# A change to a kernel

A Trainium2 kernel in raw Bass. Each change is traced through the code before it is run; then its result is given, and at the end why.

## The inputs

From the reference program:

~~~python
kernel_name = 'mk_conv_seq_d1_conv_nchw256_r2_e01132'
_drawn_inputs = setup_inputs
def setup_inputs(seed: int=0):
    np.random.seed(seed)
    _w = jnp.asarray
    def _rec_inputs():
        import jax
        import jax.numpy as jnp
        _gk = jax.random.key(seed)
        x = 7.22e-05 + 1 * jax.random.normal(jax.random.fold_in(_gk, 1), (8, 128, 32, 32), jnp.float32)
        return x
    x = _rec_inputs()
    def _L0_conv_setup():
        import jax, jax.numpy as jnp
        import numpy as np
        B, C, CI, H, W = (8, 128, 64, 32, 32)
        key = jax.random.key(seed)
        ks = jax.random.split(key, 8)
        s = 0.05
        return {'x': jax.random.normal(ks[0], (B, C, H, W), dtype=jnp.float32), 'Wq': jax.random.normal(ks[1], (CI, C), dtype=jnp.float32) * s, 'bq': jax.random.normal(ks[2], (CI,), dtype=jnp.float32) * s, 'Wk': jax.random.normal(ks[3], (CI, C), dtype=jnp.float32) * s, 'bk': jax.random.normal(ks[4], (CI,), dtype=jnp.float32) * s, 'Wv': jax.random.normal(ks[5], (C, C), dtype=jnp.float32) * s, 'bv': jax.random.normal(ks[6], (C,), dtype=jnp.float32) * s, 'gamma': jnp.zeros((1,), dtype=jnp.float32) + 0.5}
    _L0_conv_all = _L0_conv_setup()
    _L0_conv_in = {k: v for k, v in _L0_conv_all.items() if k in ('Wq', 'bq', 'Wk', 'bk', 'Wv', 'bv', 'gamma')}
    del _L0_conv_all
    return {'x': x, 'L0_conv_Wq': _L0_conv_in['Wq'], 'L0_conv_bq': _L0_conv_in['bq'], 'L0_conv_Wk': _L0_conv_in['Wk'], 'L0_conv_bk': _L0_conv_in['bk'], 'L0_conv_Wv': _L0_conv_in['Wv'], 'L0_conv_bv': _L0_conv_in['bv'], 'L0_conv_gamma': _L0_conv_in['gamma']}
def setup_inputs(seed=0):
    import zlib
    import numpy as np
    out = dict(_drawn_inputs(seed))
    spreads = {}
    factors = {'L0_conv_bq': 4.162, 'L0_conv_bk': 8.0}
    for name, (base, spread) in spreads.items():
        noise = np.random.default_rng([zlib.crc32(name.encode()), seed]).standard_normal(out[name].shape)
        drawn = base * np.exp(spread * noise) if base else spread * noise
        out[name] = jnp.asarray(drawn.astype(out[name].dtype))
    for name, factor in factors.items():
        out[name] = (out[name] * factor).astype(out[name].dtype)
    return out
~~~

## The kernel

This version passes the check below. Parts that the changes do not touch are left out, as marked.

~~~python
from contextlib import ExitStack
import concourse.bass as bass
import concourse.mybir as mybir
BATCHES = 8
CHANNELS = 128
HEAD = 64
PIXELS = 32 * 32
TILE = 128
CHUNK = 512
HALVES = PIXELS // CHUNK
TILES = PIXELS // TILE
CHUNK_TILES = CHUNK // TILE
HALF_TILES = CHUNK_TILES // 2
STEPS = HALVES * TILES
ALL_STEPS = BATCHES * STEPS
CHUNKS = BATCHES * HALVES
MAXES = 2 * CHUNK_TILES
VCOLS = 2 * CHANNELS + 2
AHEAD = 2
LAG = 2
RING = 8
IMAGES = 4
IDENTITY_MADE = 2
SETUP_MADE = 15
WARM_UP = (14, 4, 6)
FIRST = ["k0", "q0", "k1", "q1"]
FIRST_LO = ["k0", "k1"]
DVE_LOW = (0, 4, 8, 13, 15)
ALL_ON_POOL = 8
BURST = 4
SPREAD_MX, SPREAD_REST = 4, 2
def max_jobs(s):
    if s < 4:
        return [(1, 2 * s), (1, 2 * s + 1)]
    if s < 12:
        return [(2, 2 * (s - 7)), (2, 2 * (s - 7) + 1)] if 7 <= s < 11 else []
    chunk = (s + 12) // TILES
    return [(chunk, (s + 12) % TILES)] if chunk < CHUNKS else []
def side_jobs(s):
    b, k = divmod(s, STEPS)
    jobs = []
    if k == 1 and b > 0:
        jobs.append(("v", b, 1))
    if k == 4:
        jobs.append(("mt", 2 * b + 1, 0))
    if k == 6 and b > 0:
        jobs.append(("out", 2 * b - 1, 0))
    if k in (7, 11) and b + 2 < BATCHES:
        jobs.append(("qk", b + 2, (7, 11).index(k)))
    if k == 9 and b + 1 < BATCHES:
        jobs.append(("v", b + 1, 0))
    if k == 12 and b + 1 < BATCHES:
        jobs.append(("mt", 2 * b + 2, 0))
    if k == 14:
        jobs.append(("out", 2 * b, 0))
    return jobs
WORK_ORDER = [job for s in range(ALL_STEPS)
              for job in [("mx", c, i) for c, i in max_jobs(s)] + side_jobs(s)]
PLACE = {job: n for n, job in enumerate(WORK_ORDER)}
def bank_of(job):
    return PLACE[job] % 2
def job_before(job):
    n = PLACE[job] - 2
    return WORK_ORDER[n] if n >= 0 else None
def low_on_dve(s):
    return s >= ALL_ON_POOL and s % STEPS in DVE_LOW
def low_count(s):
    return sum(low_on_dve(i) == low_on_dve(s) for i in range(s + 1))
def max_count(chunk, i):
    return MAXES * chunk + i + 1
def half_count(n, h):
    return HALVES * (n - 1) + h + 1
def loads(n, each=1):
    return 16 * each * ((n + 1) // 2 if n % 2 else n // 2)
def wait(engine, semaphore, count):
    if count > 0:
        engine.wait_ge(semaphore, count)
def attention_program(nc, x, Wq, bq, Wk, bk, Wv, bv, gamma, out):
# ... lines 79 to 81 left out
    ALU = mybir.AluOpType
    ACT = mybir.ActivationFunctionType
    AX = mybir.AxisListType
    x_dram = x.rearrange("b c h w -> b c (h w)")
    out_dram = out.rearrange("b c h w -> b c (h w)")
    with ExitStack() as ctx:
        def sbuf(name, shape, dtype):
            return ctx.enter_context(nc.sbuf_tensor(name, shape, dtype))
        def psum(name, shape, dtype):
            return ctx.enter_context(nc.psum_tensor(name, shape, dtype))
        def sem(name):
            return ctx.enter_context(nc.semaphore(name))
        identity = sbuf("identity", [128, 128], fp32)
        identity_r = sbuf("identity_r", [128, 128], fp32r)
        w_qk = sbuf("w_qk", [2 * HEAD, CHANNELS], fp32)
        w_v = sbuf("w_v", [CHANNELS, CHANNELS], fp32)
# ... lines 98 to 100 left out
        w_v_t = sbuf("w_v_t", [CHANNELS, CHANNELS], fp32)
# ... lines 102 to 104 left out
        b_kk = sbuf("b_kk", [2 * HEAD, 1], fp32)
        b_qq = sbuf("b_qq", [2 * HEAD, 1], fp32)
        exp_of_identity = sbuf("exp_of_identity", [128, 1], fp32)
        b_v = sbuf("b_v", [CHANNELS, 1], fp32)
        gamma_col = sbuf("gamma_col", [128, 1], fp32)
        gamma_bv = sbuf("gamma_bv", [128, 1], fp32)
        x_sb = sbuf("x_sb", [CHANNELS, IMAGES, PIXELS], fp32)
        x_hi = sbuf("x_hi", [CHANNELS, PIXELS], fp32r)
        x_lo = sbuf("x_lo", [CHANNELS, PIXELS], fp32r)
        q_first = sbuf("q_first", [HEAD, HALVES, CHUNK], fp32)
        v_first = sbuf("v_first", [TILE, HALVES, CHUNK_TILES, CHANNELS], fp32)
        qk_hi = sbuf("qk_hi", [2 * HEAD, PIXELS], fp32r)
        qk_lo = sbuf("qk_lo", [2 * HEAD, PIXELS], fp32r)
        q_hihi = [sbuf(f"q_hihi{p}", [128, PIXELS], fp32r) for p in range(2)]
        k_hilo = [sbuf(f"k_hilo{p}", [128, PIXELS], fp32r) for p in range(2)]
        q_lomax = [sbuf(f"q_lomax{p}", [128, PIXELS], fp32r) for p in range(2)]
        k_hione = [sbuf(f"k_hione{p}", [128, PIXELS], fp32r) for p in range(2)]
        values = [sbuf(f"values{p}", [TILE, TILES, VCOLS], fp32r) for p in range(2)]
        values_b = [sbuf(f"values_b{p}", [TILE, TILES, CHANNELS + 2], bf16) for p in range(2)]
        neg_max = sbuf("neg_max", [TILE, 2, TILES], fp32)
        neg_max_r = sbuf("neg_max_r", [TILE, TILES], fp32r)
        weight = sbuf("weight", [TILE, RING, CHUNK], fp32)
        weight_hi = sbuf("weight_hi", [TILE, RING, CHUNK], fp32r)
        weight_lo = sbuf("weight_lo", [TILE, RING, CHUNK], bf16)
        low_sum = sbuf("low_sum", [TILE, CHUNK_TILES, CHANNELS + 1], fp32)
        total = sbuf("total", [TILE, CHUNK_TILES, CHANNELS + 1], fp32)
        one_over = sbuf("one_over", [TILE, CHUNK_TILES], fp32)
        scaled = sbuf("scaled", [TILE, CHUNK_TILES, CHANNELS], fp32)
        y_sb = sbuf("y_sb", [CHANNELS, HALVES, CHUNK], fp32)
        scores = psum("scores", [TILE, 2, CHUNK], fp32)
        sums = psum("sums", [TILE, CHUNK_TILES, CHUNK], fp32)
        work = psum("work", [128, 2 * CHUNK], fp32)
        w_qk_loaded = sem("w_qk_loaded")
        biases_loaded = sem("biases_loaded")
        rest_loaded = sem("rest_loaded")
        first_x_loaded = [sem(f"first_x_loaded{h}") for h in range(HALVES)]
        x_loaded = [sem(f"x_loaded{i}") for i in range(IMAGES)]
        spread_mx = [sem(f"spread_mx{p}") for p in range(2)]
        spread_rest = [sem(f"spread_rest{p}") for p in range(2)]
        last_stored = sem("last_stored")
        y_stored = [sem(f"y_stored{h}") for h in range(HALVES)]
        pool_setup = sem("pool_setup")
        first_q_lo_done = sem("first_q_lo_done")
        w_split = sem("w_split")
        x_lo_done = sem("x_lo_done")
        first_v_lo_done = sem("first_v_lo_done")
        values_b_done = sem("values_b_done")
        weight_lo_pool_done = sem("weight_lo_pool_done")
        scaled_done = sem("scaled_done")
        w_turned = sem("w_turned")
# ... lines 155 to 161 left out
        burst_done = sem("burst_done")
        sums_done = sem("sums_done")
        out_turned = sem("out_turned")
        first_hi_done = sem("first_hi_done")
        first_ones_done = sem("first_ones_done")
        first_q_done = sem("first_q_done")
        first_v_done = sem("first_v_done")
        w_v_ready = sem("w_v_ready")
        x_hi_done = sem("x_hi_done")
        qk_hi_done = sem("qk_hi_done")
        v_hi_done = sem("v_hi_done")
        weight_hi_done = sem("weight_hi_done")
        low_sum_done = sem("low_sum_done")
# ... lines 175 to 177 left out
        first_lo_done = sem("first_lo_done")
        qk_lo_done = sem("qk_lo_done")
        v_lo_done = sem("v_lo_done")
        neg_max_done = sem("neg_max_done")
        neg_max_r_done = sem("neg_max_r_done")
        weight_lo_done = sem("weight_lo_done")
        sums_freed = sem("sums_freed")
        one_over_done = sem("one_over_done")
        y_done = sem("y_done")
        last_scaled = sem("last_scaled")
        block = ctx.enter_context(nc.Block())
        def bank(i):
            return work[:, i * CHUNK:(i + 1) * CHUNK]
        def chunk(h):
            return slice(h * CHUNK, (h + 1) * CHUNK)
        def tile(t):
            return slice(t * TILE, (t + 1) * TILE)
        def tiles_of_half(half):
            return range(half * HALF_TILES, (half + 1) * HALF_TILES)
        def tiles_slice(half):
            return slice(half * HALF_TILES, (half + 1) * HALF_TILES)
        def half_columns(half):
            return slice(half * HALF_TILES * TILE, (half + 1) * HALF_TILES * TILE)
        def quarter(half):
            return slice(half * CHUNK_TILES, (half + 1) * CHUNK_TILES)
        def image(n):
            return x_sb[:, n % IMAGES]
        def by_tiles(place):
            return place.rearrange("p (t c) -> p t c", c=CHANNELS)
        def wait_x(engine, n):
            if n > 0:
                engine.wait_ge(x_loaded[n % IMAGES], 16 * (n // IMAGES + (n % IMAGES > 0)))
            else:
                for h in range(HALVES):
                    engine.wait_ge(first_x_loaded[h], 16)
        def wait_low(engine, s):
            engine.wait_ge(weight_lo_done if low_on_dve(s) else weight_lo_pool_done, low_count(s))
        def wait_lo_summed(engine, s):
            if s >= 0 and s % TILES >= TILES - BURST:
                engine.wait_ge(sums_done, 2 * (s // TILES + 1))
            elif s >= 0:
                engine.wait_ge(burst_done, s // TILES + 1)
        @block.sync
        def _(sp):
            def load_x(n):
                sp.dma_start(image(n), x_dram[n]).then_inc(x_loaded[n % IMAGES], 16)
            def spread(n):
                p = n % 2
                sp.wait_ge(qk_hi_done, half_count(n, HALVES - 1))
                wait(sp, scores_done, STEPS * (n - 1))
                sp.dma_start(k_hilo[p][0:HEAD, :].bitcast(fp32), qk_hi[HEAD:2 * HEAD, :].bitcast(fp32)).then_inc(spread_mx[p], 16)
                sp.dma_start(q_hihi[p][0:HEAD, :].bitcast(fp32), qk_hi[0:HEAD, :].bitcast(fp32)).then_inc(spread_mx[p], 16)
                sp.dma_start(q_hihi[p][HEAD:2 * HEAD, :].bitcast(fp32), qk_hi[0:HEAD, :].bitcast(fp32)).then_inc(spread_mx[p], 16)
                sp.wait_ge(qk_lo_done, half_count(n, HALVES - 1))
                sp.dma_start(k_hilo[p][HEAD:2 * HEAD, :].bitcast(fp32), qk_lo[HEAD:2 * HEAD, :].bitcast(fp32)).then_inc(spread_mx[p], 16)
                sp.dma_start(q_lomax[p][0:HEAD, :].bitcast(fp32), qk_lo[0:HEAD, :].bitcast(fp32)).then_inc(spread_rest[p], 16)
                sp.dma_start(k_hione[p][0:HEAD, :].bitcast(fp32), qk_hi[HEAD:2 * HEAD, :].bitcast(fp32)).then_inc(spread_rest[p], 16)
            def store_y(c):
                sp.wait_ge(y_done, c + 1)
                sp.dma_start(out_dram[c // HALVES][:, chunk(c % HALVES)], y_sb[:, c % HALVES]).then_inc(y_stored[c % HALVES], 16)
            sp.dma_start(w_qk[HEAD:2 * HEAD, :], Wk).then_inc(w_qk_loaded, 16)
            sp.dma_start(x_sb[:, 0, chunk(0)], x_dram[0][:, chunk(0)]).then_inc(first_x_loaded[0], 16)
            for half in range(2):
                sp.dma_start(b_qq[half * HEAD:(half + 1) * HEAD, :],
                             bq.rearrange("(p a) -> p a", a=1)).then_inc(biases_loaded, 16)
            sp.dma_start(x_sb[:, 0, chunk(1)], x_dram[0][:, chunk(1)]).then_inc(first_x_loaded[1], 16)
            sp.dma_start(w_v[:, :], Wv).then_inc(rest_loaded, 16)
            sp.dma_start(b_v[:, :], bv.rearrange("(p a) -> p a", a=1)).then_inc(rest_loaded, 16)
            sp.dma_start(gamma_col[:, :], gamma.rearrange("(p a) -> p a", a=1).broadcast_to([128, 1])).then_inc(rest_loaded, 16)
            for n in range(1, IMAGES):
                load_x(n)
            spread(1)
            for b in range(BATCHES):
                if b > 0:
                    store_y(2 * b - 1)
                    if b + IMAGES - 1 < BATCHES:
                        load_x(b + IMAGES - 1)
                if b + 2 < BATCHES:
                    spread(b + 2)
                store_y(2 * b)
            for half in range(2):
                cols = half_columns(half)
                sp.wait_ge(y_done, CHUNKS + half)
                sp.dma_start(out_dram[BATCHES - 1][:, chunk(1)][:, cols], y_sb[:, 1, cols]).then_inc(last_stored, 16)
            sp.wait_ge(y_stored[0], 16 * BATCHES)
            sp.wait_ge(y_stored[1], 16 * (BATCHES - 1))
            sp.wait_ge(last_stored, 16 * 2)
        @block.gpsimd
        def _(pool):
            pool.memset(identity[:, :], 0.0).then_inc(pool_setup, 1)
            pool.wait_ge(pool_setup, 1)
            pool.affine_select(out=identity[:, :], in_=identity[:, :], compare_op=ALU.not_equal, fill=1.0,
                               base=0, pattern=[[-1, 128]], channel_multiplier=1).then_inc(pool_setup, 1)
            pool.wait_ge(pool_setup, IDENTITY_MADE)
            pool.tensor_scalar(identity_r[:, :], identity[:, :], 0.0, 1.0, ALU.add, ALU.mult).then_inc(pool_setup, 1)
            pool.memset(low_sum[:, :, CHANNELS:CHANNELS + 1], 0.0).then_inc(pool_setup, 1)
            made = IDENTITY_MADE + 2
            for p in range(2):
# ... lines 276 to 278 left out
                pool.wait_ge(pool_setup, made + 2)
                pool.memset(q_lomax[p][HEAD:128, :].bitcast(fp32), 0.0).then_inc(pool_setup, 1)
                pool.memset(k_hione[p][HEAD:128, :].bitcast(fp32), 0.0).then_inc(pool_setup, 1)
                pool.wait_ge(pool_setup, made + 4)
                pool.memset(k_hione[p][HEAD:HEAD + 1, :].bitcast(fp32), 1.0).then_inc(pool_setup, 1)
                made += 5
            for h in range(HALVES):
                pool.wait_ge(first_hi_done, FIRST.index(f"q{h}") + 1)
                pool.wait_ge(first_q_done, h + 1)
                pool.tensor_tensor(q_lomax[0][0:HEAD, chunk(h)], q_first[:, h], q_hihi[0][0:HEAD, chunk(h)],
                                   ALU.subtract).then_inc(first_q_lo_done, 1)
            pool.wait_ge(pool_setup, made)
            pool.wait_ge(rest_loaded, 3 * 16)
            pool.tensor_scalar(gamma_bv[:, :], b_v[:, :], gamma_col[:, :], 1.0, ALU.mult, ALU.mult).then_inc(pool_setup, 1)
            pool.wait_ge(pool_setup, SETUP_MADE)
            def rest_of_x(n, h):
                pool.wait_ge(x_hi_done, half_count(n - 1, h))
                if n > 2:
                    pool.wait_ge(qk_done, half_count(n - 1, h))
                pool.tensor_tensor(x_lo[:, chunk(h)], image(n)[:, chunk(h)], x_hi[:, chunk(h)],
                                   ALU.subtract).then_inc(x_lo_done, 1)
            def first_v_rest(half):
                pool.wait_ge(first_v_done, half + 1)
                pool.wait_ge(v_hi_done, half + 1)
                pool.tensor_tensor(values[0][:, quarter(half), 0:CHANNELS], v_first[:, half],
                                   values[0][:, quarter(half), CHANNELS:2 * CHANNELS], ALU.subtract).then_inc(first_v_lo_done, 1)
            def short_values(n, half):
                pool.wait_ge(v_hi_done, HALVES * n + half + 1)
                pool.tensor_scalar(values_b[n % 2][:, quarter(half), 0:CHANNELS],
                                   values[n % 2][:, quarter(half), CHANNELS:2 * CHANNELS].bitcast(fp32), 0.0, 1.0,
                                   ALU.add, ALU.mult).then_inc(values_b_done, 1)
            def low_weights(s):
                pool.wait_ge(weight_hi_done, s + 1)
                wait_lo_summed(pool, s - RING)
                r = s % RING
                pool.tensor_tensor(weight_lo[:, r], weight[:, r], weight_hi[:, r], ALU.subtract).then_inc(weight_lo_pool_done, 1)
            def scale(c):
                pool.wait_ge(one_over_done, c + 1)
                wait(pool, out_turned, c)
                by = one_over[:, :].rearrange("p (t a) -> p t a", a=1).broadcast_to([TILE, CHUNK_TILES, CHANNELS])
                pool.tensor_tensor(scaled[:, :], total[:, :, 0:CHANNELS], by, ALU.mult).then_inc(scaled_done, 1)
            for half in range(HALVES):
                first_v_rest(half)
                short_values(0, half)
            low_weights(0)
            pool.wait_ge(w_ready, 3)
            pool.tensor_scalar(w_qk_hi[:, :], w_qk_t[:, :], 0.0, 1.0, ALU.add, ALU.mult).then_inc(w_split, 1)
            pool.wait_ge(w_split, 1)
            pool.tensor_tensor(w_qk_lo[:, :], w_qk_t[:, :], w_qk_hi[:, :], ALU.subtract).then_inc(w_split, 1)
            for s in range(ALL_STEPS):
                b, k = divmod(s, STEPS)
# ... lines 330 to 342 left out
        def _(pe):
            def wait_read_out(job):
                name, n, i = job
                if name == "mx":
                    pe.wait_ge(neg_max_done, max_count(n, i))
                elif name == "qk":
                    pe.wait_ge(qk_lo_done, half_count(n, i))
                elif name == "v":
                    pe.wait_ge(v_lo_done, half_count(n, i))
                elif name == "mt":
                    pe.wait_ge(max_rows_done, n + 1)
                elif name == "out":
                    pe.wait_ge(y_done, n + 1)
            def take_bank(job):
                held = job_before(job)
                if held is None:
                    pe.wait_ge(first_q_done, bank_of(job) + 1)
                else:
                    wait_read_out(held)
                return bank(bank_of(job))
            def project_qk(n, h, place):
                if n == 1:
                    wait_x(pe, n)
                    last = pe.matmul(place, w_qk_t[:, :], image(n)[:, chunk(h)], start=True, stop=True)
                else:
                    pe.wait_ge(w_split, 2)
                    pe.wait_ge(x_lo_done, half_count(n - 1, h))
                    pe.matmul(place, w_qk_hi[:, :], x_hi[:, chunk(h)], start=True, stop=False)
                    pe.matmul(place, w_qk_lo[:, :], x_hi[:, chunk(h)], start=False, stop=False)
                    last = pe.matmul(place, w_qk_hi[:, :], x_lo[:, chunk(h)], start=False, stop=True)
                last.then_inc(qk_done, 1)
            def project_v(n, half, place):
                for t in range(CHUNK_TILES):
                    last = pe.matmul(place[:, tile(t)], image(n)[:, tile(half * CHUNK_TILES + t)], w_v_t[:, :],
                                     start=True, stop=True)
                last.then_inc(v_done, 1)
            def max_scores(n, t, h, place):
                p = n % 2
                pe.matmul(place, q_hihi[p][:, tile(t)], k_hilo[p][:, chunk(h)], start=True, stop=True).then_inc(mx_done, 1)
            def turn_max(c, place):
                for t in range(CHUNK_TILES):
                    at = (c % HALVES) * CHUNK_TILES + t
                    last = pe.transpose(place[0:1, tile(t)].bitcast(fp32r), neg_max_r[:, at:at + 1], identity_r[:, :])
                last.then_inc(mt_done, 1)
            def turn_out(its, place):
                for it in its:
                    last = pe.transpose(place[:, tile(it)], scaled[:, it], identity[:, :])
                last.then_inc(out_turned, 1)
            def do_max(c, i):
                n, h = divmod(c, HALVES)
                if n > 0 and h == 0 and i == 0:
                    pe.wait_ge(spread_mx[n % 2], loads(n, SPREAD_MX))
                max_scores(n, h * CHUNK_TILES + i // 2, i % 2, take_bank(("mx", c, i)))
            def do_job(job):
                name, n, i = job
                place = take_bank(job)
                if name == "qk":
                    project_qk(n, i, place)
                elif name == "v":
                    wait_x(pe, n)
                    project_v(n, i, place)
                elif name == "mt":
                    pe.wait_ge(neg_max_r_done, n + 1)
                    turn_max(n, place)
                elif name == "out":
                    pe.wait_ge(scaled_done, n + 1)
                    turn_out(range(CHUNK_TILES), place)
            def score_tile(s):
                b, k = divmod(s, STEPS)
                h, j, p = k // TILES, k % TILES, b % 2
                if j == 0:
                    pe.wait_ge(max_rows_done, HALVES * b + h + 1)
                if k == 0 and b > 0:
                    pe.wait_ge(spread_rest[p], loads(b, SPREAD_REST))
                wait(pe, weight_hi_done, s - 1)
                pe.matmul(scores[:, s % 2], k_hilo[p][:, tile(j)], q_hihi[p][:, chunk(h)], start=True, stop=False)
                pe.matmul(scores[:, s % 2], k_hione[p][:, tile(j)], q_lomax[p][:, chunk(h)],
                          start=False, stop=True).then_inc(scores_done, 1)
            def sums_hi(s):
# ... lines 422 to 431 left out
                for it in range(CHUNK_TILES):
                    if j == 0 and it % HALF_TILES == 0:
                        wait(pe, sums_freed, 2 * (c - 1) + it // HALF_TILES + 1)
                    last = pe.matmul(sums[:, it, 0:VCOLS], weight_hi[:, r, tile(it)], values[p][:, j],
                                     start=(j == 0), stop=False)
                last.then_inc(hi_step, 1)
            def sums_lo(s):
# ... lines 439 to 441 left out
                if h == 0:
                    pe.wait_ge(values_b_done, HALVES * b + (k % TILES) // CHUNK_TILES + 1)
                for i in steps:
                    wait_low(pe, i)
                def lo(it, i):
                    j = i % TILES
                    return pe.matmul(sums[:, it, CHANNELS:VCOLS], weight_lo[:, i % RING, tile(it)],
                                     values_b[p][:, j], start=False, stop=(j == TILES - 1))
                for half in range(2):
# ... lines 451 to 453 left out
                    if s % TILES == TILES - 1:
                        last.then_inc(sums_done, 1)
                    elif half == 1:
                        last.then_inc(burst_done, 1)
            def keep_busy(turns, place):
                for _ in range(turns):
                    pe.transpose(place[:, 0:128], identity[:, :], identity[:, :])
            pe.wait_ge(pool_setup, IDENTITY_MADE)
            keep_busy(WARM_UP[0], sums[:, 0])
            pe.wait_ge(w_qk_loaded, 2 * 16)
            pe.transpose(bank(0)[:, 0:128], w_qk[:, :], identity[:, :]).then_inc(w_turned, 1)
            keep_busy(WARM_UP[1], sums[:, 0])
            def project_first(name):
                h = int(name[1])
                place = scores[:, h] if name[0] == "k" else bank(h)
                pe.wait_ge(first_x_loaded[h], 16)
                pe.matmul(place, (w_kk_t if name[0] == "k" else w_qq_t)[:, :].rearrange("c a m -> c (a m)"),
                          x_sb[:, 0, chunk(h)], start=True, stop=True).then_inc(first_done, 1)
            for name in FIRST[:3]:
                pe.wait_ge(w_ready, 1 if name[0] == "k" else 3)
                project_first(name)
            pe.wait_ge(first_hi_done, FIRST.index("q0") + 1)
            pe.wait_ge(first_lo_done, FIRST_LO.index("k0") + 1)
            for t in range(CHUNK_TILES):
                max_scores(0, t, 0, sums[:, t])
            project_first(FIRST[3])
            pe.wait_ge(first_ones_done, HALVES)
            pe.wait_ge(rest_loaded, 3 * 16)
            pe.transpose(scores[:, 0, 0:128], w_v[:, :], identity[:, :]).then_inc(w_turned, 1)
            pe.wait_ge(first_lo_done, FIRST_LO.index("k1") + 1)
            for t in range(CHUNK_TILES):
                pe.wait_ge(neg_max_done, t + 1)
                max_scores(0, t, 1, sums[:, t])
                if t % HALF_TILES == HALF_TILES - 1:
                    pe.wait_ge(w_v_ready, 1)
                    project_v(0, t // HALF_TILES, scores[:, t // HALF_TILES])
            for h in range(HALVES):
                pe.wait_ge(neg_max_done, CHUNK_TILES + h + 1)
                project_qk(1, h, sums[:, h])
            pe.wait_ge(neg_max_r_done, 1)
            pe.wait_ge(pool_setup, SETUP_MADE)
            turn_max(0, sums[:, 2])
            keep_busy(WARM_UP[2], sums[:, 3])
            pe.wait_ge(first_q_lo_done, HALVES)
            pe.wait_ge(first_hi_done, len(FIRST))
            for s in range(AHEAD):
                pe.wait_ge(first_v_done, s + 1)
                score_tile(s)
            for s in range(ALL_STEPS + LAG):
                if s + AHEAD < ALL_STEPS:
                    score_tile(s + AHEAD)
# ... lines 505 to 517 left out
            for half in range(2):
                pe.wait_ge(last_scaled, half + 1)
                turn_out(tiles_of_half(half), scores[:, half])
        @block.scalar
        def _(act):
            act.dma_start(w_qk[0:HEAD, :], Wq).then_inc(w_qk_loaded, 16)
            for half in range(2):
                act.dma_start(b_kk[half * HEAD:(half + 1) * HEAD, :],
                              bk.rearrange("(p a) -> p a", a=1)).then_inc(biases_loaded, 16)
            act.wait_ge(pool_setup, IDENTITY_MADE)
            act.activation(exp_of_identity[:, :], identity[:, 0:1], ACT.Exp)
            def round_qk(n, h, place):
                act.wait_ge(qk_done, half_count(n, h))
                if h == 0 and n > 1:
                    act.wait_ge(spread_rest[(n - 1) % 2], loads(n - 1, SPREAD_REST))
                    act.wait_ge(spread_mx[(n - 1) % 2], loads(n - 1, SPREAD_MX))
                act.activation(qk_hi[:, chunk(h)], place, ACT.Identity, bias=b_qk[:, :]).then_inc(qk_hi_done, 1)
            def round_x(n, h):
                wait_x(act, n)
                if n > 2:
                    act.wait_ge(qk_done, half_count(n - 1, h))
                act.activation(x_hi[:, chunk(h)], image(n)[:, chunk(h)], ACT.Copy).then_inc(x_hi_done, 1)
            def round_v(n, half, place):
                act.wait_ge(v_done, HALVES * n + half + 1)
                act.activation(values[n % 2][:, quarter(half), CHANNELS:2 * CHANNELS], by_tiles(place),
                               ACT.Copy).then_inc(v_hi_done, 1)
            def write_max_rows(c, place):
                n, h = divmod(c, HALVES)
                act.wait_ge(mt_done, c + 1)
                act.activation(q_lomax[n % 2][HEAD:HEAD + 1, chunk(h)], place[0:1, :], ACT.Copy).then_inc(max_rows_done, 1)
            def do_job(job):
                name, n, i = job
                if name == "qk":
                    round_qk(n, i, bank(bank_of(job)))
                elif name == "v":
                    round_v(n, i, bank(bank_of(job)))
                elif name == "mt":
                    write_max_rows(n, bank(bank_of(job)))
            def exponentials(s):
                r = s % RING
                act.wait_ge(scores_done, s + 1)
                if s >= RING:
                    wait_low(act, s - RING)
                act.activation(weight[:, r], scores[:, s % 2], ACT.Exp)
                wait(act, hi_step, s - RING + 1)
                act.activation(weight_hi[:, r], scores[:, s % 2], ACT.Exp).then_inc(weight_hi_done, 1)
            def take_low_sum(c, half):
                act.wait_ge(sums_done, 2 * c + half + 1)
                wait(act, sums_freed, 2 * (c - 1) + half + 1)
                act.activation(low_sum[:, tiles_slice(half), 0:CHANNELS], sums[:, tiles_slice(half), 0:CHANNELS],
                               ACT.Copy).then_inc(low_sum_done, 1)
            act.wait_ge(biases_loaded, 4 * 16)
            for i, name in enumerate(FIRST):
                h = int(name[1])
                act.wait_ge(first_done, i + 1)
                if name[0] == "k":
                    act.activation(k_hilo[0][:, chunk(h)], scores[:, h], ACT.Identity, bias=b_kk[:, :]).then_inc(first_hi_done, 1)
                else:
                    act.activation(q_hihi[0][:, chunk(h)], bank(h), ACT.Identity, bias=b_qq[:, :]).then_inc(first_hi_done, 1)
                    act.activation(q_first[:, h], bank(h)[0:HEAD, :], ACT.Identity, bias=b_qq[0:HEAD, :]).then_inc(first_q_done, 1)
                if name == "k1":
                    for i in range(HALVES):
                        act.activation(k_hione[0][0:HEAD, chunk(i)], scores[0:HEAD, i], ACT.Identity,
                                       bias=b_kk[0:HEAD, :]).then_inc(first_ones_done, 1)
            act.wait_ge(w_turned, 2)
            act.activation(w_v_t[:, :], scores[:, 0, 0:128], ACT.Copy, scale=gamma_col[:, :]).then_inc(w_v_ready, 1)
            for half in range(HALVES):
                round_v(0, half, scores[:, half])
                act.activation(v_first[:, half], by_tiles(scores[:, half]), ACT.Copy).then_inc(first_v_done, 1)
            act.wait_ge(pool_setup, SETUP_MADE)
            write_max_rows(0, sums[:, 2])
            for s in range(AHEAD):
                round_qk(1, s, sums[:, s])
                exponentials(s)
            for s in range(ALL_STEPS):
                b, k = divmod(s, STEPS)
                if s + AHEAD < ALL_STEPS:
                    exponentials(s + AHEAD)
                if s >= LAG and (s - LAG) % TILES == TILES - 1:
                    for half in range(2):
                        take_low_sum((s - LAG) // TILES, half)
                for job in side_jobs(s):
                    do_job(job)
                if k in (3, 5) and b + 2 < BATCHES:
                    round_x(b + 2, (3, 5).index(k))
            for half in range(2):
                take_low_sum(CHUNKS - 1, half)
        @block.vector
        def _(dve):
            def rest_of_qk(n, h, place):
                dve.wait_ge(qk_hi_done, half_count(n, h))
                dve.scalar_tensor_tensor(qk_lo[:, chunk(h)], place, b_qk[:, :], qk_hi[:, chunk(h)],
                                         ALU.add, ALU.subtract).then_inc(qk_lo_done, 1)
            def rest_of_v(n, half, place):
                dve.wait_ge(v_hi_done, HALVES * n + half + 1)
                dve.tensor_tensor(values[n % 2][:, quarter(half), 0:CHANNELS], by_tiles(place),
                                  values[n % 2][:, quarter(half), CHANNELS:2 * CHANNELS], ALU.subtract).then_inc(v_lo_done, 1)
            def maximum(t, h, place):
                dve.reduce_max(neg_max[:, h, t:t + 1], place, AX.X, negate=True).then_inc(neg_max_done, 1)
            def round_max(c):
                cols = quarter(c % HALVES)
                dve.wait_ge(neg_max_done, MAXES * (c + 1))
                wait(dve, mt_done, c - 1)
                dve.tensor_tensor(neg_max_r[:, cols], neg_max[:, 0, cols], neg_max[:, 1, cols],
                                  ALU.min).then_inc(neg_max_r_done, 1)
            def finish(c, place):
                n, h = divmod(c, HALVES)
                dve.wait_ge(out_turned, c + 1)
                dve.wait_ge(pool_setup, SETUP_MADE)
                wait(dve, y_stored[h], 16 * n)
                dve.scalar_tensor_tensor(y_sb[:, h], place, gamma_bv[:, :], image(n)[:, chunk(h)],
                                         ALU.add, ALU.add).then_inc(y_done, 1)
            def do_max(c, i):
                n, h = divmod(c, HALVES)
                dve.wait_ge(mx_done, max_count(c, i))
                maximum(h * CHUNK_TILES + i // 2, i % 2, bank(bank_of(("mx", c, i))))
                if i == MAXES - 1:
                    round_max(c)
            def do_job(job):
                name, n, i = job
                if name == "qk":
                    rest_of_qk(n, i, bank(bank_of(job)))
                elif name == "v":
                    rest_of_v(n, i, bank(bank_of(job)))
                elif name == "out":
                    finish(n, bank(bank_of(job)))
            def low_weights(s):
                r = s % RING
                dve.wait_ge(weight_hi_done, s + 1)
                wait_lo_summed(dve, s - RING)
                dve.tensor_tensor(weight_lo[:, r], weight[:, r], weight_hi[:, r], ALU.subtract).then_inc(weight_lo_done, 1)
            def add_half(c, half):
                its = tiles_slice(half)
                dve.wait_ge(low_sum_done, 2 * c + half + 1)
                if half == 0:
                    wait(dve, scaled_done, c)
                dve.tensor_tensor(total[:, its], sums[:, its, CHANNELS:2 * CHANNELS + 1], low_sum[:, its],
                                  ALU.add).then_inc(sums_freed, 1)
            def invert(c, first, last):
                its = slice(first * HALF_TILES, (last + 1) * HALF_TILES)
                dve.wait_ge(sums_freed, 2 * c + last + 1)
                dve.reciprocal(one_over[:, its], total[:, its, CHANNELS]).then_inc(one_over_done, 1)
            def turned_twice(cols):
                return bank(0)[:, cols].rearrange("c (a m) -> c a m", a=1).broadcast_to([CHANNELS, 2, HEAD])
            dve.wait_ge(w_turned, 1)
            dve.tensor_copy(w_kk_t[:, :], turned_twice(slice(HEAD, 2 * HEAD))).then_inc(w_ready, 1)
            dve.tensor_copy(w_qq_t[:, :], turned_twice(slice(0, HEAD))).then_inc(w_ready, 1)
            dve.tensor_copy(w_qk_t[:, :], bank(0)[:, 0:2 * HEAD]).then_inc(w_ready, 1)
            dve.wait_ge(biases_loaded, 4 * 16)
            dve.tensor_copy(b_qk[0:HEAD, :], b_qq[0:HEAD, :]).then_inc(b_ready, 1)
            dve.tensor_copy(b_qk[HEAD:2 * HEAD, :], b_kk[HEAD:2 * HEAD, :]).then_inc(b_ready, 1)
            def first_lo(h):
                dve.wait_ge(first_hi_done, FIRST.index(f"k{h}") + 1)
                low = slice(HEAD, 2 * HEAD)
                dve.scalar_tensor_tensor(k_hilo[0][low, chunk(h)], scores[low, h], b_kk[low, :],
                                         k_hilo[0][low, chunk(h)], ALU.add, ALU.subtract).then_inc(first_lo_done, 1)
            def first_maximum(t, h):
                dve.wait_ge(mx_done, h * CHUNK_TILES + t + 1)
                maximum(t, h, sums[:, t])
            first_lo(0)
            first_maximum(0, 0)
            first_maximum(1, 0)
            first_lo(1)
            first_maximum(2, 0)
            first_maximum(3, 0)
            for t in range(CHUNK_TILES):
                first_maximum(t, 1)
            round_max(0)
            for h in range(HALVES):
                rest_of_qk(1, h, sums[:, h])
            for s in range(ALL_STEPS):
                b, k = divmod(s, STEPS)
                if s > 0:
                    for job in side_jobs(s - 1):
                        do_job(job)
                for c, i in max_jobs(s):
                    do_max(c, i)
                if s + 1 < ALL_STEPS and low_on_dve(s + 1):
                    low_weights(s + 1)
                if s >= LAG and (s - LAG) % TILES == TILES - 1:
                    c = (s - LAG) // TILES
                    for half in range(2):
                        add_half(c, half)
                    invert(c, 0, 1)
            c = CHUNKS - 1
            for half in range(2):
                add_half(c, half)
            for half in range(2):
                invert(c, half, half)
                dve.wait_ge(out_turned, c)
                dve.wait_ge(one_over_done, c + half + 1)
                for it in tiles_of_half(half):
                    done = dve.tensor_scalar(scaled[:, it], total[:, it, 0:CHANNELS], one_over[:, it:it + 1],
                                             1.0, ALU.mult, ALU.mult)
                done.then_inc(last_scaled, 1)
            n, h = divmod(c, HALVES)
            dve.wait_ge(y_stored[h], 16 * n)
            for half in range(2):
                dve.wait_ge(out_turned, c + half + 1)
                cols = half_columns(half)
                dve.scalar_tensor_tensor(y_sb[:, h, cols], scores[:, half, cols], gamma_bv[:, :],
                                         image(n)[:, chunk(h)][:, cols], ALU.add, ALU.add).then_inc(y_done, 1)
_INS = ["x", "L0_conv_Wq", "L0_conv_bq", "L0_conv_Wk", "L0_conv_bk", "L0_conv_Wv", "L0_conv_bv", "L0_conv_gamma"]
_OUT = (BATCHES, CHANNELS, 32, 32)
def kernel(**inputs):
# ... lines 723 to 727 left out
    for name in _INS:
        a = np.ascontiguousarray(inputs[name])
        arrays[f"in_{name}"] = a
        args.append(nc.dram_tensor(f"in_{name}", a.shape, mybir.dt.from_np(a.dtype), kind="ExternalInput").ap())
    args.append(nc.dram_tensor("out_0", _OUT, mybir.dt.float32, kind="ExternalOutput").ap())
# ... lines 733 to 736 left out
~~~

## The check

Each version is built for the chip and then run in the instruction-level simulator with its race detector on. The run must end, and the outputs must be finite and agree with the reference within bounds. A version can fail by a data race, a semaphore race, a deadlock, NaN or inf, wrong values, a read of memory that it has not written, or a refusal by the build. The simulator fills memory that was never written with NaN and refuses most reads of bytes that still belong to an earlier tile.

## Change 1, to the kernel above

~~~diff
--- before.py
+++ after.py
@@ -22,16 +22,15 @@
 IMAGES = 4
 IDENTITY_MADE = 2
 SETUP_MADE = 15
-WARM_UP = (14, 4, 6)
+WARM_UP = (10, 4)
 FIRST = ["k0", "q0", "k1", "q1"]
-FIRST_LO = ["k0", "k1"]
 DVE_LOW = (0, 4, 8, 13, 15)
 ALL_ON_POOL = 8
 BURST = 4
 SPREAD_MX, SPREAD_REST = 4, 2
 def max_jobs(s):
-    if s < 4:
-        return [(1, 2 * s), (1, 2 * s + 1)]
+    if s < 3:
+        return [(1, 2 * s + 2), (1, 2 * s + 3)]
     if s < 12:
         return [(2, 2 * (s - 7)), (2, 2 * (s - 7) + 1)] if 7 <= s < 11 else []
     chunk = (s + 12) // TILES
@@ -54,8 +53,9 @@
     if k == 14:
         jobs.append(("out", 2 * b, 0))
     return jobs
-WORK_ORDER = [job for s in range(ALL_STEPS)
-              for job in [("mx", c, i) for c, i in max_jobs(s)] + side_jobs(s)]
+FIRST_MAXES = [("mx", 1, 0), ("mx", 1, 1)]
+WORK_ORDER = FIRST_MAXES + [job for s in range(ALL_STEPS)
+                            for job in [("mx", c, i) for c, i in max_jobs(s)] + side_jobs(s)]
 PLACE = {job: n for n, job in enumerate(WORK_ORDER)}
 def bank_of(job):
     return PLACE[job] % 2
@@ -111,6 +111,7 @@
         x_sb = sbuf("x_sb", [CHANNELS, IMAGES, PIXELS], fp32)
         x_hi = sbuf("x_hi", [CHANNELS, PIXELS], fp32r)
         x_lo = sbuf("x_lo", [CHANNELS, PIXELS], fp32r)
+        k_first = sbuf("k_first", [2 * HEAD, CHUNK], fp32)
         q_first = sbuf("q_first", [HEAD, HALVES, CHUNK], fp32)
         v_first = sbuf("v_first", [TILE, HALVES, CHUNK_TILES, CHANNELS], fp32)
         qk_hi = sbuf("qk_hi", [2 * HEAD, PIXELS], fp32r)
@@ -121,7 +122,7 @@
         k_hione = [sbuf(f"k_hione{p}", [128, PIXELS], fp32r) for p in range(2)]
         values = [sbuf(f"values{p}", [TILE, TILES, VCOLS], fp32r) for p in range(2)]
         values_b = [sbuf(f"values_b{p}", [TILE, TILES, CHANNELS + 2], bf16) for p in range(2)]
-        neg_max = sbuf("neg_max", [TILE, 2, TILES], fp32)
+        neg_max = sbuf("neg_max", [TILE, TILES, 2], fp32)
         neg_max_r = sbuf("neg_max_r", [TILE, TILES], fp32r)
         weight = sbuf("weight", [TILE, RING, CHUNK], fp32)
         weight_hi = sbuf("weight_hi", [TILE, RING, CHUNK], fp32r)
@@ -145,6 +146,7 @@
         y_stored = [sem(f"y_stored{h}") for h in range(HALVES)]
         pool_setup = sem("pool_setup")
         first_q_lo_done = sem("first_q_lo_done")
+        first_k_lo_done = sem("first_k_lo_done")
         w_split = sem("w_split")
         x_lo_done = sem("x_lo_done")
         first_v_lo_done = sem("first_v_lo_done")
@@ -165,6 +167,7 @@
         first_hi_done = sem("first_hi_done")
         first_ones_done = sem("first_ones_done")
         first_q_done = sem("first_q_done")
+        first_k_done = sem("first_k_done")
         first_v_done = sem("first_v_done")
         w_v_ready = sem("w_v_ready")
         x_hi_done = sem("x_hi_done")
@@ -235,8 +238,10 @@
             def store_y(c):
                 sp.wait_ge(y_done, c + 1)
                 sp.dma_start(out_dram[c // HALVES][:, chunk(c % HALVES)], y_sb[:, c % HALVES]).then_inc(y_stored[c % HALVES], 16)
-            sp.dma_start(w_qk[HEAD:2 * HEAD, :], Wk).then_inc(w_qk_loaded, 16)
             sp.dma_start(x_sb[:, 0, chunk(0)], x_dram[0][:, chunk(0)]).then_inc(first_x_loaded[0], 16)
+            for half in range(2):
+                sp.dma_start(b_kk[half * HEAD:(half + 1) * HEAD, :],
+                             bk.rearrange("(p a) -> p a", a=1)).then_inc(biases_loaded, 16)
             for half in range(2):
                 sp.dma_start(b_qq[half * HEAD:(half + 1) * HEAD, :],
                              bq.rearrange("(p a) -> p a", a=1)).then_inc(biases_loaded, 16)
@@ -282,6 +287,12 @@
                 pool.wait_ge(pool_setup, made + 4)
                 pool.memset(k_hione[p][HEAD:HEAD + 1, :].bitcast(fp32), 1.0).then_inc(pool_setup, 1)
                 made += 5
+            low = slice(HEAD, 2 * HEAD)
+            pool.wait_ge(first_k_done, 1)
+            pool.wait_ge(first_hi_done, FIRST.index("k1") + 1)
+            pool.tensor_tensor(k_hilo[0][low, chunk(1)], k_first[low, :], k_hilo[0][low, chunk(1)],
+                               ALU.subtract).then_inc(first_k_lo_done, 1)
+            pool.wait_ge(first_k_lo_done, 1)
             for h in range(HALVES):
                 pool.wait_ge(first_hi_done, FIRST.index(f"q{h}") + 1)
                 pool.wait_ge(first_q_done, h + 1)
@@ -473,29 +484,32 @@
                 pe.wait_ge(w_ready, 1 if name[0] == "k" else 3)
                 project_first(name)
             pe.wait_ge(first_hi_done, FIRST.index("q0") + 1)
-            pe.wait_ge(first_lo_done, FIRST_LO.index("k0") + 1)
+            pe.wait_ge(first_lo_done, 1)
             for t in range(CHUNK_TILES):
                 max_scores(0, t, 0, sums[:, t])
             project_first(FIRST[3])
-            pe.wait_ge(first_ones_done, HALVES)
+            pe.wait_ge(first_q_done, 1)
             pe.wait_ge(rest_loaded, 3 * 16)
-            pe.transpose(scores[:, 0, 0:128], w_v[:, :], identity[:, :]).then_inc(w_turned, 1)
-            pe.wait_ge(first_lo_done, FIRST_LO.index("k1") + 1)
+            pe.transpose(bank(0)[:, 0:128], w_v[:, :], identity[:, :]).then_inc(w_turned, 1)
+            pe.wait_ge(first_k_lo_done, 1)
             for t in range(CHUNK_TILES):
                 pe.wait_ge(neg_max_done, t + 1)
                 max_scores(0, t, 1, sums[:, t])
                 if t % HALF_TILES == HALF_TILES - 1:
                     pe.wait_ge(w_v_ready, 1)
+                    pe.wait_ge(first_k_done, 1)
+                    pe.wait_ge(first_ones_done, HALVES)
                     project_v(0, t // HALF_TILES, scores[:, t // HALF_TILES])
-            for h in range(HALVES):
-                pe.wait_ge(neg_max_done, CHUNK_TILES + h + 1)
-                project_qk(1, h, sums[:, h])
+            pe.wait_ge(first_hi_done, len(FIRST))
+            for name, c, i in FIRST_MAXES:
+                do_max(c, i)
+            pe.wait_ge(neg_max_done, CHUNK_TILES + 1)
+            project_qk(1, 0, sums[:, 0])
             pe.wait_ge(neg_max_r_done, 1)
             pe.wait_ge(pool_setup, SETUP_MADE)
             turn_max(0, sums[:, 2])
-            keep_busy(WARM_UP[2], sums[:, 3])
+            project_qk(1, 1, sums[:, 1])
             pe.wait_ge(first_q_lo_done, HALVES)
-            pe.wait_ge(first_hi_done, len(FIRST))
             for s in range(AHEAD):
                 pe.wait_ge(first_v_done, s + 1)
                 score_tile(s)
@@ -521,9 +535,7 @@
         @block.scalar
         def _(act):
             act.dma_start(w_qk[0:HEAD, :], Wq).then_inc(w_qk_loaded, 16)
-            for half in range(2):
-                act.dma_start(b_kk[half * HEAD:(half + 1) * HEAD, :],
-                              bk.rearrange("(p a) -> p a", a=1)).then_inc(biases_loaded, 16)
+            act.dma_start(w_qk[HEAD:2 * HEAD, :], Wk).then_inc(w_qk_loaded, 16)
             act.wait_ge(pool_setup, IDENTITY_MADE)
             act.activation(exp_of_identity[:, :], identity[:, 0:1], ACT.Exp)
             def round_qk(n, h, place):
@@ -576,19 +588,22 @@
                     act.activation(q_hihi[0][:, chunk(h)], bank(h), ACT.Identity, bias=b_qq[:, :]).then_inc(first_hi_done, 1)
                     act.activation(q_first[:, h], bank(h)[0:HEAD, :], ACT.Identity, bias=b_qq[0:HEAD, :]).then_inc(first_q_done, 1)
                 if name == "k1":
+                    low = slice(HEAD, 2 * HEAD)
+                    act.activation(k_first[low, :], scores[low, 1], ACT.Identity, bias=b_kk[low, :]).then_inc(first_k_done, 1)
                     for i in range(HALVES):
                         act.activation(k_hione[0][0:HEAD, chunk(i)], scores[0:HEAD, i], ACT.Identity,
                                        bias=b_kk[0:HEAD, :]).then_inc(first_ones_done, 1)
             act.wait_ge(w_turned, 2)
-            act.activation(w_v_t[:, :], scores[:, 0, 0:128], ACT.Copy, scale=gamma_col[:, :]).then_inc(w_v_ready, 1)
+            act.activation(w_v_t[:, :], bank(0)[:, 0:128], ACT.Copy, scale=gamma_col[:, :]).then_inc(w_v_ready, 1)
             for half in range(HALVES):
                 round_v(0, half, scores[:, half])
                 act.activation(v_first[:, half], by_tiles(scores[:, half]), ACT.Copy).then_inc(first_v_done, 1)
             act.wait_ge(pool_setup, SETUP_MADE)
             write_max_rows(0, sums[:, 2])
+            round_qk(1, 0, sums[:, 0])
             for s in range(AHEAD):
-                round_qk(1, s, sums[:, s])
                 exponentials(s)
+            round_qk(1, 1, sums[:, 1])
             for s in range(ALL_STEPS):
                 b, k = divmod(s, STEPS)
                 if s + AHEAD < ALL_STEPS:
@@ -600,8 +615,13 @@
                     do_job(job)
                 if k in (3, 5) and b + 2 < BATCHES:
                     round_x(b + 2, (3, 5).index(k))
+            c = CHUNKS - 1
             for half in range(2):
-                take_low_sum(CHUNKS - 1, half)
+                act.wait_ge(one_over_done, c + half + 1)
+                wait(act, sums_freed, 2 * c)
+                for it in tiles_of_half(half):
+                    act.activation(low_sum[:, it, 0:CHANNELS], sums[:, it, 0:CHANNELS], ACT.Copy,
+                                   scale=one_over[:, it:it + 1]).then_inc(low_sum_done, 1)
         @block.vector
         def _(dve):
             def rest_of_qk(n, h, place):
@@ -613,13 +633,12 @@
                 dve.tensor_tensor(values[n % 2][:, quarter(half), 0:CHANNELS], by_tiles(place),
                                   values[n % 2][:, quarter(half), CHANNELS:2 * CHANNELS], ALU.subtract).then_inc(v_lo_done, 1)
             def maximum(t, h, place):
-                dve.reduce_max(neg_max[:, h, t:t + 1], place, AX.X, negate=True).then_inc(neg_max_done, 1)
+                dve.reduce_max(neg_max[:, t, h:h + 1], place, AX.X, negate=True).then_inc(neg_max_done, 1)
             def round_max(c):
                 cols = quarter(c % HALVES)
                 dve.wait_ge(neg_max_done, MAXES * (c + 1))
                 wait(dve, mt_done, c - 1)
-                dve.tensor_tensor(neg_max_r[:, cols], neg_max[:, 0, cols], neg_max[:, 1, cols],
-                                  ALU.min).then_inc(neg_max_r_done, 1)
+                dve.tensor_reduce(neg_max_r[:, cols], neg_max[:, cols], AX.X, ALU.min).then_inc(neg_max_r_done, 1)
             def finish(c, place):
                 n, h = divmod(c, HALVES)
                 dve.wait_ge(out_turned, c + 1)
@@ -666,25 +685,22 @@
             dve.wait_ge(biases_loaded, 4 * 16)
             dve.tensor_copy(b_qk[0:HEAD, :], b_qq[0:HEAD, :]).then_inc(b_ready, 1)
             dve.tensor_copy(b_qk[HEAD:2 * HEAD, :], b_kk[HEAD:2 * HEAD, :]).then_inc(b_ready, 1)
-            def first_lo(h):
-                dve.wait_ge(first_hi_done, FIRST.index(f"k{h}") + 1)
+            def first_lo():
+                dve.wait_ge(first_hi_done, FIRST.index("k0") + 1)
                 low = slice(HEAD, 2 * HEAD)
-                dve.scalar_tensor_tensor(k_hilo[0][low, chunk(h)], scores[low, h], b_kk[low, :],
-                                         k_hilo[0][low, chunk(h)], ALU.add, ALU.subtract).then_inc(first_lo_done, 1)
+                dve.scalar_tensor_tensor(k_hilo[0][low, chunk(0)], scores[low, 0], b_kk[low, :],
+                                         k_hilo[0][low, chunk(0)], ALU.add, ALU.subtract).then_inc(first_lo_done, 1)
             def first_maximum(t, h):
                 dve.wait_ge(mx_done, h * CHUNK_TILES + t + 1)
                 maximum(t, h, sums[:, t])
-            first_lo(0)
-            first_maximum(0, 0)
-            first_maximum(1, 0)
-            first_lo(1)
-            first_maximum(2, 0)
-            first_maximum(3, 0)
-            for t in range(CHUNK_TILES):
-                first_maximum(t, 1)
+            first_lo()
+            for h in range(HALVES):
+                for t in range(CHUNK_TILES):
+                    first_maximum(t, h)
             round_max(0)
-            for h in range(HALVES):
-                rest_of_qk(1, h, sums[:, h])
+            for name, c, i in FIRST_MAXES:
+                do_max(c, i)
+            rest_of_qk(1, 0, sums[:, 0])
             for s in range(ALL_STEPS):
                 b, k = divmod(s, STEPS)
                 if s > 0:
@@ -692,6 +708,8 @@
                         do_job(job)
                 for c, i in max_jobs(s):
                     do_max(c, i)
+                if s == 1:
+                    rest_of_qk(1, 1, sums[:, 1])
                 if s + 1 < ALL_STEPS and low_on_dve(s + 1):
                     low_weights(s + 1)
                 if s >= LAG and (s - LAG) % TILES == TILES - 1:
@@ -700,15 +718,18 @@
                         add_half(c, half)
                     invert(c, 0, 1)
             c = CHUNKS - 1
+            dve.wait_ge(scaled_done, c)
+            dve.wait_ge(out_turned, c)
             for half in range(2):
-                add_half(c, half)
+                its = tiles_slice(half)
+                dve.wait_ge(sums_done, 2 * c + half + 1)
+                dve.reciprocal(one_over[:, its], sums[:, its, 2 * CHANNELS]).then_inc(one_over_done, 1)
             for half in range(2):
-                invert(c, half, half)
-                dve.wait_ge(out_turned, c)
-                dve.wait_ge(one_over_done, c + half + 1)
                 for it in tiles_of_half(half):
-                    done = dve.tensor_scalar(scaled[:, it], total[:, it, 0:CHANNELS], one_over[:, it:it + 1],
-                                             1.0, ALU.mult, ALU.mult)
+                    dve.wait_ge(low_sum_done, 2 * c + it + 1)
+                    dve.wait_ge(one_over_done, c + half + 1)
+                    done = dve.scalar_tensor_tensor(scaled[:, it], sums[:, it, CHANNELS:2 * CHANNELS], one_over[:, it:it + 1],
+                                                    low_sum[:, it, 0:CHANNELS], ALU.mult, ALU.add)
                 done.then_inc(last_scaled, 1)
             n, h = divmod(c, HALVES)
             dve.wait_ge(y_stored[h], 16 * n)
~~~

### Trace

1. The diff in order.
- Constants: `WARM_UP` loses an entry and `FIRST_LO` goes. Chunk 1's maxima become `FIRST_MAXES` (i 0, 1) plus steps 0 to 2 (i 2 to 7).
- Buffers and semaphores: adds `k_first` (2 KiB per partition), `first_k_done` and `first_k_lo_done`. `neg_max` becomes `[TILE, TILES, 2]`.
- DMA: Wk moves to the scalar queue, bk to sync.
- Pool: makes the low part of `k_hilo[0]` for chunk 1.
- PE: Wv is turned into work bank 0 instead of `scores[:,0]`. `FIRST_MAXES` precede `project_qk(1,0)`; `project_qk(1,1)` follows `turn_max`.
- ACT: writes `k_first`. `round_qk(1,1)` follows two exponentials. The last chunk's low sums are scaled by `one_over`.
- DVE: `tensor_reduce` in `round_max`, one `first_lo`, `rest_of_qk(1,1)` at s == 1, and a new tail.

2. Does the job order keep bank parity? Places 0, 1 are mx(1,0), mx(1,1); s=0 adds (1,2), (1,3); s=1 (1,4), (1,5); s=2 (1,6), (1,7); s=3 nothing. Then s=4 adds ("mt",1,0) at place 8, as before. Every later place, such as mx(2,0) at s=7, is unchanged.

3. Loads. `w_qk_loaded` still totals 32 (two on the scalar queue), and `biases_loaded` totals 64 from four DMAs. PE waits for 2*16, ACT and DVE for 4*16; both are full totals, so queue order does not matter. `WARM_UP[2]` has no remaining use.

4. Space. The large buffers come to roughly 148 KiB: x 16, x_hi/lo 8, the q/k set 32, values about 20, weights 40, the rest about 32. Another 2 KiB is harmless.

5. `k_first`. ACT writes partitions 64..127 from `scores[low, 1]` after `first_done` 3, then increments `first_k_done`. Pool waits for `first_k_done` 1 and `first_hi_done` 3 (k0, q0, k1), then subtracts in place on `k_hilo[0][low, chunk(1)]`. All operands are in SBUF and start at partition 64. Does anyone read those bytes as the high part? PE first reads chunk 1 after `pe.wait_ge(first_k_lo_done, 1)`. Is there a cycle? ACT's k1 needs only PE's third projection, which waits on DVE's `w_ready`, nothing later on Pool. It is acyclic.

6. DVE's `first_lo(1)` went. It read `scores[low, 1]` and PE waited on it before overwriting that bank. The bank's readers are now ACT only: `k_hilo`, `k_first`, `k_hione`. Before `project_v` PE waits for `first_k_done` 1 and `first_ones_done` 2. For `scores[:,0]`, DVE's read is covered by `first_lo_done` 1. DVE on partitions 64..127 beside ACT's `k_hione` read on 0..63 falls in different quadrants, which the Trainium skill's PSUM page allows.

7. The Wv turn in bank 0. q0 lives there, with ACT reading it twice; `pe.wait_ge(first_q_done, 1)` follows the second read. DVE's weight copies from bank 0 were closed by `w_ready` 3 before q0. ACT reads the turned Wv into `w_v_t`, and `FIRST_MAXES` then write bank 0 after PE has passed `w_v_ready` 1. Bank 1 is taken after `first_q_done` 2. These orders hold.

8. `FIRST_MAXES`. c=1 gives n=0, h=1, so i=0 and 1 use q tile 4 against k chunks 0 and 1. q tile 4 needs q1's rounding: `first_hi_done` 4 is waited for just before. `mx_done` reaches 9 and 10, and DVE waits for max_count(1,0)=9 and 10. PE's (1,2) at bank 0 waits for `neg_max_done` 9, which DVE gives before `rest_of_qk(1,0)`.

9. The sums banks. `project_qk(1,0)` into bank 0 waits for `neg_max_done` 5, i.e. t=0, h=1 read. `turn_max` into bank 2 and `project_qk(1,1)` into bank 1 follow `neg_max_r_done` 1, which needs all eight maxima. `b_qk` is ordered for ACT through the DVE increments behind `neg_max_done` 5 and then `qk_done`, the same count as before.

10. Could ACT, PE and DVE cycle at startup? ACT: mt_done 1, qk_done 1, scores_done 1 and 2, qk_done 2. PE issues both projections and the turn before `score_tile(0)`, which waits for `max_rows_done` 1, incremented before ACT's first exponential. Without the second projection ahead of the tiles this would be tight; it is ahead. DVE: 9, 10, qk_hi_done 1, maxima at s=0 and s=1, then qk_hi_done 2. ACT reaches `round_qk(1,1)` with no DVE wait in between.

11. When may `sums_hi(0)` overwrite sums bank 1? DVE now reads it at s == 1, after maxima (1,4) and (1,5), which PE issues in its own loop. The guard and the place of `sums_hi` in PE's step are left out (lines 422 to 431, 505 to 517). If the sums trail by `LAG` = 2, PE has issued the step-1 maxima and a wait for `qk_lo_done` 2 is met. If `sums_hi(0)` ran at step 0 behind that wait, the order would hang. The printed lines do not decide this; it remains the open risk.

12. `round_max`. `neg_max[:, cols]` is [128,4,2], reduced over the innermost axis with min to [128,4], the same number as the former min of two. `maximum` writes `[:, t, h:h+1]`, matching. The read waits for `neg_max_done` 8(c+1), covering the same-engine hazard. Min adds nothing, so fp32r output only rounds as before. The argument order (axis, op) of `tensor_reduce` is something the Trainium skill does not say; the shown `reduce_max` also puts the axis third.

13. Tail, c=15. Before overwriting `one_over` and `scaled`, DVE waits for `scaled_done` 15 and `out_turned` 15 (chunks 0..14). It waits for `sums_done` 31 and 32 and inverts column 256. Formerly that column was added to `low_sum[..., 128]`, which is zero, so the denominator agrees. `one_over_done` goes 15 → 16 → 17, and ACT waits for 16 and 17.

14. ACT's overwrite of `low_sum` waits for `sums_freed` 30, reached by chunk 14's second add. `low_sum_done` stands at 30, then rises once per tile to 34; DVE waits for 31..34. Dropping chunk 15's `sums_freed` increments starves nobody visible: PE's largest count is 2*14+1+1=30.

15. Do ACT and DVE meet in a sums bank? While DVE inverts banks 2 and 3, ACT may read only 0 and 1. ACT enters 2 and 3 after count 17. DVE reads bank `it` after ACT's increment for that tile, while ACT is on a later bank. PE's low sums for half 1 use other banks than half 0's readers.

16. Values and operands. ACT gives low·inv, and DVE gives high·inv + low·inv, equal to (high+low)·inv within rounding. `scalar_tensor_tensor` has one PSUM tensor, an SBUF pointer scalar and one SBUF tensor, which is legal. `one_over` written by DVE is waited for before its reuse. `last_scaled` still sits on each half's last tile, and `y_done` still ends at 17.

17. Weighing. Every new handover closes on a printed wait. The riskiest new access is DVE's late read of `sums[:, 1]`, whose reuse guard is unseen, though the read ends before step 2, consistent with `LAG` = 2. The riskiest fully visible one, PE overwriting `scores[:, 1]`, is closed by `pe.wait_ge(first_k_done, 1)` with `first_ones_done`. The forecast is a pass, with a deadlock at the unseen `sums_hi` placement as the main alternative.

Verdict before the run: it passes the check (chance of passing: 81 in 100).

### Result

The version passed the check.

## Why change 1 passed

A near version failed with a data race:

~~~text
RaceCondition: Serialization hazard (Pool instruction with Q7 core 0 reading SBUF partitions 64-79 then Pool instruction with Q7 core 4 reading SBUF partitions 64-79): the earlier instruction is Pool instruction #20 and engine Pool is only synchronized with Pool instructions through #19 when the current instruction issues; two Q7 cores both reading, or both writing, the same 16 SBUF partitions at the same time can corrupt data and hang the Pool engine (seen on trn2 hardware). Make the Pool engine wait for the earlier instruction's completion before it issues the current one.
Earlier instruction:
[cut]
~~~

From that version to this one:

~~~diff
--- before.py
+++ after.py
@@ -293,4 +293,5 @@
             pool.tensor_tensor(k_hilo[0][low, chunk(1)], k_first[low, :], k_hilo[0][low, chunk(1)],
                                ALU.subtract).then_inc(first_k_lo_done, 1)
+            pool.wait_ge(first_k_lo_done, 1)
             for h in range(HALVES):
                 pool.wait_ge(first_hi_done, FIRST.index(f"q{h}") + 1)
~~~

The easiest place to break is the new Pool subtract on `k_hilo[0][low, chunk(1)]`. Its operands start at partition 64, so Q7 core 0 serves partitions 64-79. A Pool instruction over all 128 partitions gives the same partitions to core 4. The `pool.wait_ge(first_k_lo_done, 1)` after the subtract keeps them apart, because Pool issues nothing further until the subtract has completed.

The near version lacks only that line. Its message has core 0, then core 4, reading partitions 64-79, with nothing synchronizing Pool past the earlier instruction. The earlier one is likely the subtract. The two `q_lomax[0][0:HEAD, ...]` subtracts between touch only partitions 0-63, so the later one is likely the `gamma_bv` `tensor_scalar`. Its waits, on `pool_setup` (`made`) and `rest_loaded`, do not cover the subtract. PE's wait on `first_k_lo_done` orders PE, not Pool.

The deciding rule comes from the message: two Q7 cores must not both read, or both write, the same 16 partitions at once. The Trainium skill's GPSIMD page adds that consecutive Pool instructions are no barrier between cores.

On a chip. No chip run of this version is shown, and a pass in the simulator leaves that open.

The trace in hindsight. The outcome was right, but no step closes the real risk. Step 5 follows the Pool subtract and notes that its operands "start at partition 64", yet never looks at the next Pool instructions or at `pool.wait_ge(first_k_lo_done, 1)`, which step 1 also omits. Step 17 is false in "Every new handover closes on a printed wait": by step 11, the reuse guard for `rest_of_qk(1, 1, sums[:, 1])` is not printed. Step 17's "the read ends before step 2" is a guess, since DVE's loop index does not order PE. Step 11 rests on left-out lines. The pass settles its doubt about a hang, and the build's acceptance of `tensor_reduce` in step 12. The recounted semaphore values in steps 8, 9, 13 and 14 hold.

To carry over. When a Pool compute instruction starting at partition 64 is added, check that Pool is past its completion, by a wait or an explicit drain, before a later Pool instruction starting at another partition reads through a different core the same 16 partitions that it reads, or writes the same ones that it writes: both only reading is enough.
